# Background weight quantisation: schedule, output ring, and the order of quantised stores against the FFN chunk loads

A Trainium2 kernel in raw Bass for eight cores, reviewed for correctness before it was run.

## The reference

~~~python
import numpy as np
import jax
import jax.numpy as jnp
def _softmax(x, axis=-1):
    return jax.nn.softmax(x, axis=axis)
def _gelu(x):
    return jax.nn.gelu(x, approximate=True)
def _silu(x):
    return jax.nn.silu(x)
def _sigmoid(x):
    return jax.nn.sigmoid(x)
def _layernorm(x, axis=-1, eps=1e-5):
    m = jnp.mean(x, axis=axis, keepdims=True)
    v = jnp.var(x, axis=axis, keepdims=True)
    return (x - m) / jnp.sqrt(v + eps)
def _scatter_add(tgt, idx, src, axis=0):
    return tgt.at[idx].add(src)
def _segment_sum(src, seg, n):
    return jax.ops.segment_sum(src, seg, n)
kernel_name = 'mk_seq_postln_d1_jaxref_1024_fc5a3f'
def setup_inputs(seed: int = 0):
    np.random.seed(seed)
    _w = jnp.asarray
    def _L0_attn_setup():
        import jax, jax.numpy as jnp
        import numpy as np
        NUM_HEADS = 16
        key = jax.random.key(seed)
        ks = jax.random.split(key, 9)
        B, L, D = (8, 1024, 1024)
        H, dk, dv = (NUM_HEADS, 64, 64)
        s = 0.02
        return {'x': jax.random.normal(ks[0], (B, L, D), dtype=jnp.float32), 'Wq': jax.random.normal(ks[1], (D, H * dk), dtype=jnp.float32) * s, 'bq': jax.random.normal(ks[2], (H * dk,), dtype=jnp.float32) * s, 'Wk': jax.random.normal(ks[3], (D, H * dk), dtype=jnp.float32) * s, 'bk': jax.random.normal(ks[4], (H * dk,), dtype=jnp.float32) * s, 'Wv': jax.random.normal(ks[5], (D, H * dv), dtype=jnp.float32) * s, 'bv': jax.random.normal(ks[6], (H * dv,), dtype=jnp.float32) * s, 'Wo': jax.random.normal(ks[7], (H * dv, D), dtype=jnp.float32) * s, 'bo': jax.random.normal(ks[8], (D,), dtype=jnp.float32) * s}
    _L0_attn_in = _L0_attn_setup()
    def _L0_ffn_setup():
        import jax, jax.numpy as jnp
        import numpy as np
        EPS = 1e-05
        def _quantize(W):
            gamma = jnp.mean(jnp.abs(W))
            return jnp.clip(jnp.round(W / (gamma + EPS)), -1.0, 1.0)
        key = jax.random.key(seed)
        k_x, k_w1, k_b1, k_w2, k_b2 = jax.random.split(key, 5)
        n_embd = 1024
        d_ff = 4 * n_embd
        B, S = (4, 4096)
        bound1 = 1.0 / np.sqrt(n_embd)
        bound2 = 1.0 / np.sqrt(d_ff)
        x = jax.random.normal(k_x, (B, S, n_embd), dtype=jnp.float32)
        W1 = jax.random.uniform(k_w1, (d_ff, n_embd), jnp.float32, -bound1, bound1)
        b1 = jax.random.uniform(k_b1, (d_ff,), jnp.float32, -bound1, bound1)
        W2 = jax.random.uniform(k_w2, (n_embd, d_ff), jnp.float32, -bound2, bound2)
        b2 = jax.random.uniform(k_b2, (n_embd,), jnp.float32, -bound2, bound2)
        return {'x': x, 'W1': W1, 'b1': b1, 'W2': W2, 'b2': b2}
    _L0_ffn_in = _L0_ffn_setup()
    _d = {
        "L0_attn_x": _L0_attn_in["x"],
        "L0_attn_Wq": _L0_attn_in["Wq"],
        "L0_attn_bq": _L0_attn_in["bq"],
        "L0_attn_Wk": _L0_attn_in["Wk"],
        "L0_attn_bk": _L0_attn_in["bk"],
        "L0_attn_Wv": _L0_attn_in["Wv"],
        "L0_attn_bv": _L0_attn_in["bv"],
        "L0_attn_Wo": _L0_attn_in["Wo"],
        "L0_attn_bo": _L0_attn_in["bo"],
        "L0_ffn_W1": _L0_ffn_in["W1"],
        "L0_ffn_b1": _L0_ffn_in["b1"],
        "L0_ffn_W2": _L0_ffn_in["W2"],
        "L0_ffn_b2": _L0_ffn_in["b2"],
    }
    _x0 = _d["L0_attn_x"]
    _d["L0_attn_x"] = jax.random.normal(jax.random.fold_in(jax.random.key(seed), 1), (2, 8192, 1024), dtype=_x0.dtype)
    del _x0
    return _d
def reference(L0_attn_x, L0_attn_Wq, L0_attn_bq, L0_attn_Wk, L0_attn_bk, L0_attn_Wv, L0_attn_bv, L0_attn_Wo, L0_attn_bo, L0_ffn_W1, L0_ffn_b1, L0_ffn_W2, L0_ffn_b2):
    def _L0_attn_ref(x, Wq, bq, Wk, bk, Wv, bv, Wo, bo):
        import jax, jax.numpy as jnp
        import numpy as np
        NUM_HEADS = 16
        B, L, D = x.shape
        H = NUM_HEADS
        scale = 1.0 / jnp.sqrt(jnp.asarray(D, jnp.float32))
        Q = (x @ Wq + bq) * scale
        K = (x @ Wk + bk) * scale
        V = x @ Wv + bv
        dk = Q.shape[-1] // H
        dv = V.shape[-1] // H
        Qr = jnp.transpose(Q.reshape(B * H, dk, L), (0, 2, 1))
        Kr = K.reshape(B * H, dk, L)
        w = jnp.matmul(Qr, Kr)
        w = jax.nn.softmax(w.astype(jnp.float32), axis=-1).astype(w.dtype)
        Vr = jnp.transpose(V.reshape(B * H, dv, L), (0, 2, 1))
        a = jnp.matmul(w, Vr).reshape(B, L, D)
        return a @ Wo + bo
    def _L0_ffn_ref(x, W1, b1, W2, b2):
        import jax, jax.numpy as jnp
        import numpy as np
        EPS = 1e-05
        def _quantize(W):
            gamma = jnp.mean(jnp.abs(W))
            return jnp.clip(jnp.round(W / (gamma + EPS)), -1.0, 1.0)
        Wq1 = _quantize(W1)
        Wq2 = _quantize(W2)
        h = jax.nn.relu(jnp.einsum('bsd,fd->bsf', x, Wq1) + b1)
        out = jnp.einsum('bsf,df->bsd', h, Wq2) + b2
        return out
    x = L0_attn_x
    x = _layernorm(x + _L0_attn_ref(x, L0_attn_Wq, L0_attn_bq, L0_attn_Wk, L0_attn_bk, L0_attn_Wv, L0_attn_bv, L0_attn_Wo, L0_attn_bo), axis=-1)
    x = _layernorm(x + _L0_ffn_ref(x, L0_ffn_W1, L0_ffn_b1, L0_ffn_W2, L0_ffn_b2), axis=-1)
    return x
~~~

## The kernel before

This version passed the check below.

~~~python
import numpy as np
import concourse.bass as bass
import concourse.mybir as mybir
from concourse.bass_utils import run_bass_kernel_spmd
from contextlib import ExitStack
F32 = mybir.dt.float32
BF16 = mybir.dt.bfloat16
AF = mybir.ActivationFunctionType
ALU = mybir.AluOpType
AX = mybir.AxisListType
AP = bass.AP
NB = 4
NP = 8
STEPS = 64
HSTEPS = NP * STEPS
TOTAL = NB * HSTEPS
DRAIN = 3
PTR = 8
QR = 3
WR = 6
CR = 3
O_AT = 25
SOFT_SCALE = float(2.0 ** -10)
LN_EPS = 1e-5
QN = 4096 * 1024
RECS = 8
NORM_LAG = 3
LN_GAP = 13
def slots_of(group):
    return 64 if group[0] == "f2" else 16
def ffn_groups(h):
    return ([("o", h, t) for t in range(4)] + [("f1", h, i) for i in range(16)]
            + [("f2", h, i) for i in range(4)])
PRO = ([("k", 0, m) for m in range(4)] + [("q", 0, 0)] + [("v", 0, f) for f in range(4)])
HEADS = [[("q", 0, m) for m in range(1, 4)] + [("k", h, m) for h in range(1, 4) for m in range(4)]
         + [("v", h, f) for h in range(1, 4) for f in range(4)]
         + [("q", h, m) for h in range(1, 4) for m in range(4)]] + [ffn_groups(h) for h in range(3)]
ATT = [g for head in HEADS for g in head]
TAIL = ffn_groups(3)
GROUPS = PRO + ATT + TAIL
GIDX = {g: i for i, g in enumerate(GROUPS)}
NPRO, NATT = len(PRO), len(PRO) + len(ATT)
def value_units(s):
    out = []
    for p in ((s - 3) // STEPS - 1, (s - 3) // STEPS):
        r = s - STEPS * p
        if not (0 <= p < NB * NP and 5 <= r <= STEPS + 2):
            continue
        if r < 7:
            out += [(p, 0, r - 5), (p, 1, r - 5)]
        else:
            g, second = (r - 3) // 2, (r - 3) % 2
            out.append((p, g, (g + 1 + second) % 2))
    return out
def value_count(p, g):
    return 2 * (32 * p + g) + 2 + (g == 0)
def is_switch(group, k):
    return k % 8 == 4 if group[0] == "f2" else k == 8
def plan():
    at = {}
    for h in range(NB):
        need = sum(slots_of(g) for g in HEADS[h])
        first = HSTEPS * h + (O_AT if h else 1)
        rate = need / (HSTEPS - (O_AT + LN_GAP + 8 if h else 16)) + 0.03
        s, credit, free = first, 0.0, 0
        for g in HEADS[h]:
            G, n = GIDX[g], slots_of(g)
            if g == ("f1", h - 1, 0):
                free = max(free, s + LN_GAP)
            at[G] = []
            while len(at[G]) < n:
                r = s % STEPS
                top = 0 if r in (5, 6) else 3 if r in (3, 4) else 2
                credit = min(credit + rate, 4.0)
                k = 0
                while s >= free and k < top and credit >= 1 and len(at[G]) < n:
                    if len(at[G]) == n - 1 and r in (1, 2, 3):
                        break
                    if k > 0 and is_switch(g, len(at[G])):
                        break
                    at[G].append(s)
                    k += 1
                    credit -= 1
                if len(at[G]) == n:
                    free = s + 2
                s += 1
        assert s <= HSTEPS * (h + 1) - 2, (h, s)
    return at
FILL_AT = plan()
FILL = [0] * (TOTAL + DRAIN)
for steps in FILL_AT.values():
    for one in steps:
        FILL[one] += 1
ENDS = {FILL_AT[G][-1]: G for G in range(NPRO, NATT)}
def bank(G):
    if G < NPRO:
        return G % 3, G - 3
    if G < NATT:
        return 0, (G - 1 if G > NPRO else 6)
    i = G - NATT
    return i % 3, (G - 3 if i >= 3 else G - 1 if i == 0 else -1)
def side_plan():
    ends = set(ENDS)
    norm, prep = {}, {}
    def is_free(s, long):
        return not (s in norm or s in ends or s - 1 in ends or s + 1 in ends or long and s + 2 in ends
                    or s % STEPS in (1, 2, 3) or long and s % STEPS == 0)
    for p in range(NB * NP - 1):
        s = STEPS * (p + 1) + 4
        for k in range(RECS + 2):
            while not is_free(s, False):
                s += 1
            norm[s] = (p, k)
            s += 1
    s = 6
    for i in range(128):
        if i in (32, 64):
            s += 14
        while not is_free(s, i >= 64) or i >= 64 and s + 1 in norm:
            s += 1
        prep[s] = i
        s += 4
    return norm, prep
NORM, PREP = side_plan()
NORMED = {p: s for s, (p, k) in NORM.items() if k == RECS + 1}
assert all(NORMED[NP * h - 1] < HSTEPS * h + O_AT for h in range(1, NB))
THR_AT = {s: i // 32 for s, i in PREP.items() if i in (31, 63)}
QUANT_END = [next(s for s, i in PREP.items() if i == n) for n in (95, 127)]
def chunk_group(c):
    h, i = c // 48, c % 48
    if i < 16:
        return GIDX["f1", h, i], True
    return GIDX["f2", h, (i - 16) // 8], (i - 16) % 8 == 7
def chunk_inc(c):
    return sum(1 for k in range(c + 1) if not chunk_group(k)[1])
CHUNK_INC = [chunk_inc(c) for c in range(48 * NB)]
STAGED = [g for g in PRO + ATT if g[0] == "q" or (g[0] in "kv" and g[1] >= 1)]
SIDX = {g: i for i, g in enumerate(STAGED)}
def staged_count(n, ring):
    return sum(32 if STAGED[k][0] == "q" else 16 for k in range(n + 1) if k % ring == n % ring)
SR = 3
KV_AT = 22
def build_nc():
    nc = bass.Bass("TRN2", target_bir_lowering=False)
    def dram(name, shape, dtype=F32, kind="ExternalInput"):
        return nc.dram_tensor(name, shape, dtype, kind=kind)
    xh = dram("x", [2048, 1024])
    xth = dram("xT", [NB, 128, 4096])
    wh = {k: dram(n, [128, 8192]) for k, n in (("q", "Wq"), ("k", "Wk"), ("v", "Wv"), ("o", "Wo"))}
    bqh, bkh, boh, b2h = (dram(n, [1024]) for n in ("bq", "bk", "bo", "b2"))
    bvh, b1h = dram("bv", [128, 8]), dram("b1", [128, 32])
    w1h, w2h = dram("W1", [16, 128, 2048]), dram("W2", [16, 128, 2048])
    yh = dram("y", [2048, 1024], kind="ExternalOutput")
    wq1h = dram("wq1", [16, 128, 2048], BF16, "Internal")
    wq2h = dram("wq2", [16, 128, 2048], BF16, "Internal")
    qsh = dram("qs", [NB, 64, 8192], BF16, "Internal")
    ksh = dram("ks", [NB, 128, 4096], BF16, "Internal")
    vsh = dram("vs", [NB, 128, 4096], BF16, "Internal")
    gscrh = dram("gscr", [256], F32, "Internal")
    off = [16512]
    def alloc(name, shape, dtype):
        at = off[0]
        nbytes = shape[-1] * (2 if dtype == BF16 else 4)
        off[0] = at + ((nbytes + 31) // 32) * 32
        assert off[0] <= 229344, f"sbuf overflow at {name}: {off[0]}"
        return nc.alloc_sbuf_tensor_at(name, shape, dtype, offset=at)
    K = alloc("K", [128, 4096], BF16)
    V = alloc("V", [128, 8192], BF16)
    Q = alloc("Q", [128, QR * 1024], BF16)
    PT = alloc("PT", [128, PTR * 1024], BF16)
    o_sb = alloc("o_sb", [128, 1024], F32)
    rec = alloc("rec", [64, 1024], F32)
    A2 = alloc("A2", [128, 4096], BF16)
    x1 = alloc("x1", [128, 4096], F32)
    bo_bc = alloc("bo_bc", [128, 1024], F32)
    b2_bc = alloc("b2_bc", [128, 1024], F32)
    stg = alloc("stg", [128, SR * 1024], BF16)
    Wch = alloc("Wch", [128, CR * 1024], F32)
    tq = alloc("tq", [128, 1024], BF16)
    qout = alloc("qout", [128, 2048], BF16)
    b1c = alloc("b1c", [128, 32], F32)
    bvc = alloc("bvc", [128, 8], F32)
    gcol = alloc("gcol", [128, 64], F32)
    gacc = alloc("gacc", [128, 2], F32)
    grow = alloc("grow", [128, 128], F32)
    gsum = alloc("gsum", [128, 2], F32)
    thr = alloc("thr", [128, 4], F32)
    stats = alloc("stats", [128, 12], F32)
    mv = alloc("mv", [128, 8], F32)
    rstd = alloc("rstd", [128, 4], F32)
    vareps = alloc("vareps", [128, 1], F32)
    mhalf = alloc("mhalf", [128, 1], F32)
    warm = alloc("warm", [1, 16], F32)
    A0 = off[0]
    W = {"k": alloc("Wk_sb", [128, 8192], BF16), "v": alloc("Wv_sb", [128, 8192], BF16)}
    C0 = off[0]
    W["q"] = alloc("Wq_sb", [128, 8192], BF16)
    xT = [alloc(f"xT{i}", [128, 4096], BF16) for i in range(3)]
    bk_bc = alloc("bk_bc", [128, 1024], F32)
    bq_bc = alloc("bq_bc", [128, 1024], F32)
    off[0] = A0
    Wo = alloc("Wo_sb", [128, 8192], BF16)
    ring = [alloc(f"ring{i}", [128, 2048], BF16) for i in range(4)]
    assert off[0] == C0
    ring += [alloc(f"ring{i}", [128, 2048], BF16) for i in range(4, 6)]
    hT = alloc("hT", [128, 16384], BF16)
    x1T = alloc("x1T", [128, 4096], BF16)
    x1bf = [alloc(f"x1bf{i}", [128, 1024], BF16) for i in range(2)]
    with ExitStack() as es:
        E = es.enter_context
        psS = E(nc.psum_tensor("psS", [128, 2048], F32))
        psO = E(nc.psum_tensor("psO", [128, 1024], F32))
        psF = E(nc.psum_tensor("psF", [128, 1024], F32))
        def sem(name):
            return E(nc.semaphore(name))
        sW = {k: sem(f"sW{k}") for k in "kqvo"}
        sXT = [sem(f"sXT{i}") for i in range(3)]
        sBias, sBias2 = sem("sBias"), sem("sBias2")
        sStg = [sem(f"sStg{i}") for i in range(SR)]
        sQ = [sem(f"sQ{i}") for i in range(QR)]
        sK = [sem(f"sK{i}") for i in range(4)]
        sV = [sem(f"sV{i}") for i in range(4)]
        sRing = [sem(f"sRing{i}") for i in range(WR)]
        sWch = [sem(f"sWch{i}") for i in range(CR)]
        sQw = [sem(f"sQw{i}") for i in range(2)]
        sGs, sGr = sem("sGs"), sem("sGr")
        sX1 = [sem(f"sX1{i}") for i in range(4)]
        sY = [sem(f"sY{i}") for i in range(4)]
        sX1T = [sem(f"sX1T{i}") for i in range(2)]
        pS, pV, pF, pW, pX = sem("pS"), sem("pV"), sem("pF"), sem("pW"), sem("pX")
        aExp = sem("aExp")
        vInit, vEv, vO, vRec, vMul = sem("vInit"), sem("vEv"), sem("vO"), sem("vRec"), sem("vMul")
        vPrep, vGacc, vX1bf, vLn1, vY = sem("vPrep"), sem("vGacc"), sem("vX1bf"), sem("vLn1"), sem("vY")
        vMv, vOwn = sem("vMv"), sem("vOwn")
        gInit, gBo, gB2, gVar, gRstd = sem("gInit"), sem("gBo"), sem("gB2"), sem("gVar"), sem("gRstd")
        blk = E(nc.Block())
        def out_banks(G):
            i = bank(G)[0]
            if i == 0:
                return psF[:, 0:512], psF[:, 512:1024]
            at = (i - 1) * 1024
            return psS[:, at:at + 512], psS[:, at + 512:at + 1024]
        @blk.gpsimd
        def _(e):
            def load_xt(h):
                e.dma_start(xT[h % 3][:, :], AP(xth, h * 524288, [[4096, 128], [1, 4096]])
                            ).then_inc(sXT[h % 3], 16)
            def load_w(k):
                e.dma_start(W[k][:, :], wh[k].ap()[:, :]).then_inc(sW[k], 16)
            e.memset(mhalf[:, :], -0.5).then_inc(gInit, 1)
            load_xt(0)
            load_w("k")
            load_w("q")
            load_w("v")
            load_xt(1)
            load_xt(2)
            def load_x1(h, t):
                if h > 0:
                    e.wait_ge(sY[t], 16 * h)
                e.dma_start(x1[:, t * 1024:t * 1024 + 1024],
                            AP(xh, (h * 512 + t * 128) * 1024, [[1024, 128], [1, 1024]])).then_inc(sX1[t], 16)
            def add_bo(h, t):
                e.wait_ge(sX1[t], 16 * (h + 1))
                e.tensor_tensor(x1[:, t * 1024:t * 1024 + 1024], x1[:, t * 1024:t * 1024 + 1024],
                                bo_bc[:, :], ALU.add).then_inc(gBo, 1)
            def add_b2(h, t):
                e.wait_ge(vLn1, 4 * h + t + 1)
                e.tensor_tensor(x1[:, t * 1024:t * 1024 + 1024], x1[:, t * 1024:t * 1024 + 1024],
                                b2_bc[:, :], ALU.add).then_inc(gB2, 1)
            def inverse_std(t):
                inverse[0] += 1
                e.wait_ge(vMv, inverse[0])
                if inverse[0] > 1:
                    e.wait_ge(gRstd, inverse[0] - 1)
                e.tensor_scalar(vareps[:, :], mv[:, 2 * t + 1:2 * t + 2], LN_EPS, None, ALU.add).then_inc(gVar, 1)
                e.wait_ge(gVar, inverse[0])
                e.tensor_tensor(rstd[:, t:t + 1], vareps[:, :], mhalf[:, :], ALU.pow).then_inc(gRstd, 1)
            inverse = [0]
            e.wait_ge(gInit, 1)
            e.wait_ge(sBias2, 2 * 16)
            for s in range(TOTAL):
                if s in ENDS and GROUPS[ENDS[s]][0] == "o":
                    inverse_std(GROUPS[ENDS[s]][2])
                if s in ENDS and GROUPS[ENDS[s]][0] == "f2" and GROUPS[ENDS[s]][2] % 2 == 1:
                    inverse_std(GROUPS[ENDS[s]][2] - 1)
                    inverse_std(GROUPS[ENDS[s]][2])
                if s in ENDS:
                    kind, h, i = GROUPS[ENDS[s]]
                    if (kind, h, i) == ("q", 0, 3):
                        e.wait_ge(pF, ENDS[s] + 1)
                        load_xt(3)
                    if (kind, h, i) == ("k", 3, 3):
                        e.wait_ge(pF, ENDS[s] + 1)
                        e.dma_start(Wo[:, :], wh["o"].ap()[:, :]).then_inc(sW["o"], 16)
                        for t in range(4):
                            load_x1(0, t)
                        for t in range(4):
                            add_bo(0, t)
                    if kind == "o":
                        add_b2(h, i)
                    if kind == "f2" and i % 2 == 1:
                        load_x1(h + 1, i - 1)
                        load_x1(h + 1, i)
                        add_bo(h + 1, i - 1)
                        add_bo(h + 1, i)
            for t in range(4):
                inverse_std(t)
                add_b2(NB - 1, t)
            for t in range(4):
                inverse_std(t)
        @blk.sync
        def _(e):
            e.dma_start(bk_bc[:, :], AP(bkh, 0, [[0, 128], [1, 1024]])).then_inc(sBias, 16)
            e.dma_start(bq_bc[:, :], AP(bqh, 0, [[0, 128], [1, 1024]])).then_inc(sBias, 16)
            e.dma_start(bvc[:, :], bvh.ap()[:, :]).then_inc(sBias, 16)
            e.dma_start(b1c[:, :], b1h.ap()[:, :]).then_inc(sBias, 16)
            def store_stage(G):
                kind, h, m = GROUPS[G]
                e.wait_ge(vEv, 2 * G + 2)
                n = SIDX[kind, h, m]
                at = (n % SR) * 1024
                if kind == "v":
                    e.dma_start(AP(vsh, h * 524288 + m * 1024, [[4096, 128], [1, 1024]]),
                                stg[:, at:at + 1024]).then_inc(sStg[n % SR], 16)
                    return
                if kind == "k":
                    e.dma_start(AP(ksh, h * 524288 + m * 1024, [[4096, 128], [1, 1024]]),
                                stg[:, at:at + 1024]).then_inc(sStg[n % SR], 16)
                    return
                for par in range(2):
                    e.dma_start(AP(qsh, h * 524288 + (2 * m + par) * 1024, [[8192, 64], [1, 1024]]),
                                stg[64 * par:64 * par + 64, at:at + 1024]).then_inc(sStg[n % SR], 16)
            def load_q(p):
                h, j = p // NP, p % NP
                n = SIDX["q", h, j // 2]
                e.wait_ge(sStg[n % SR], staged_count(n, SR))
                if p >= QR:
                    e.wait_ge(pS, STEPS * (p - QR + 1))
                for par in range(2):
                    e.dma_start(Q[64 * par:64 * par + 64, (p % QR) * 1024:(p % QR) * 1024 + 1024],
                                AP(qsh, h * 524288 + j * 1024, [[8192, 64], [1, 1024]])).then_inc(sQ[p % QR], 16)
            def load_kv(h, m):
                p = NP * h - 1
                if m == 0:
                    for kind in "kv":
                        for i in range(4):
                            n = SIDX[kind, h, i]
                            e.wait_ge(sStg[n % SR], staged_count(n, SR))
                e.wait_ge(pS, STEPS * p + 16 * m + 16)
                e.dma_start(K[:, m * 1024:m * 1024 + 1024],
                            AP(ksh, h * 524288 + m * 1024, [[4096, 128], [1, 1024]])).then_inc(sK[m], 16)
                e.wait_ge(pV, value_count(p, 8 * m + 7))
                for j in (2 * m, 2 * m + 1):
                    e.dma_start(AP(V, j * 1024, [[8192, 128], [128, 8], [1, 64]]),
                                AP(vsh, h * 524288 + j * 64, [[4096, 128], [512, 8], [1, 64]])).then_inc(sV[m], 16)
            def load_chunk(c):
                if c >= WR:
                    G, ends = chunk_group(c - WR)
                    if ends:
                        e.wait_ge(pF, G + 1)
                    else:
                        e.wait_ge(pW, CHUNK_INC[c - WR])
                else:
                    e.wait_ge(pF, GIDX["q", 3, 3] + 1)
                i = c % 48
                if i < 16:
                    e.dma_start(ring[c % WR][:, :], AP(wq1h, i * 262144, [[2048, 128], [1, 2048]])
                                ).then_inc(sRing[c % WR], 16)
                else:
                    e.dma_start(ring[c % WR][:, :], AP(wq2h, (i % 16) * 262144, [[2048, 128], [1, 2048]])
                                ).then_inc(sRing[c % WR], 16)
            def prep_load(i):
                if i >= CR:
                    e.wait_ge(vPrep, i - CR + 1)
                src = w1h if i % 64 < 32 else w2h
                e.dma_start(Wch[:, (i % CR) * 1024:(i % CR) * 1024 + 1024],
                            AP(src, (i % 32 // 2) * 262144 + (i % 2) * 1024, [[2048, 128], [1, 1024]])
                            ).then_inc(sWch[i % CR], 16)
            def prep_store(i):
                e.wait_ge(vPrep, i + 1)
                dst = wq1h if i % 64 < 32 else wq2h
                e.dma_start(AP(dst, (i % 32 // 2) * 262144 + (i % 2) * 1024, [[2048, 128], [1, 1024]]),
                            qout[:, (i % 2) * 1024:(i % 2) * 1024 + 1024]).then_inc(sQw[i % 2], 16)
            def threshold(w):
                e.wait_ge(vGacc, w + 1)
                e.dma_start(AP(gscrh, 128 * w, [[1, 128], [1, 1]]), gacc[:, w:w + 1]).then_inc(sGs, 16)
                e.wait_ge(sGs, 16 * (w + 1))
                e.dma_start(grow[:, :], AP(gscrh, 128 * w, [[0, 128], [1, 128]])).then_inc(sGr, 16)
            def transpose_x1(h, t):
                e.wait_ge(vX1bf, 4 * h + t + 1)
                e.dma_start_transpose(AP(x1T, t * 128, [[4096, 128], [512, 8], [1, 128]]),
                                      x1bf[t % 2][:, :]).then_inc(sX1T[t % 2], 16)
            def store_y(h, t):
                e.wait_ge(vY, 4 * h + t + 1)
                e.dma_start(AP(yh, (h * 512 + t * 128) * 1024, [[1024, 128], [1, 1024]]),
                            x1[:, t * 1024:t * 1024 + 1024]).then_inc(sY[t], 16)
            store_stage(GIDX["q", 0, 0])
            load_q(0)
            load_q(1)
            e.wait_ge(pS, 1)
            e.dma_start(bo_bc[:, :], AP(boh, 0, [[0, 128], [1, 1024]])).then_inc(sBias2, 16)
            e.dma_start(b2_bc[:, :], AP(b2h, 0, [[0, 128], [1, 1024]])).then_inc(sBias2, 16)
            for i in range(CR):
                prep_load(i)
            chunk = 0
            for s in range(TOTAL):
                if s in ENDS:
                    G = ENDS[s]
                    kind, h, i = GROUPS[G]
                    if (kind, h, i) in SIDX:
                        store_stage(G)
                    if kind == "o":
                        transpose_x1(h, i)
                    if kind == "f2" and i % 2 == 1:
                        store_y(h, i - 1)
                        store_y(h, i)
                if s in PREP:
                    i = PREP[s]
                    if i + CR < 128:
                        prep_load(i + CR)
                    if i >= 64:
                        prep_store(i)
                if s in THR_AT:
                    threshold(THR_AT[s])
                if s % STEPS == 20 and 2 <= s // STEPS + 1 < NB * NP:
                    load_q(s // STEPS + 1)
                if (s - KV_AT) % 16 == 0 and KV_AT <= (s + STEPS) % HSTEPS < KV_AT + STEPS:
                    h = (s + STEPS) // HSTEPS
                    if 1 <= h < NB:
                        load_kv(h, ((s + STEPS) % HSTEPS - KV_AT) // 16)
                while chunk < 48 * NB:
                    if chunk >= WR:
                        G, ends = chunk_group(chunk - WR)
                        if G >= NATT:
                            break
                        i = (chunk - WR) % 48
                        last = FILL_AT[G][15 if i < 16 else (i - 16) % 8 * 8 + 7]
                    else:
                        last = ENDS_OF["q", 3, 3]
                    if max(last, QUANT_END[0 if chunk < 16 else 1]) > s:
                        break
                    if 16 <= chunk < 48:
                        e.wait_ge(sQw[0], 16 * 32)
                        e.wait_ge(sQw[1], 16 * 32)
                    elif chunk < 16:
                        e.wait_ge(sQw[0], 16 * 16)
                        e.wait_ge(sQw[1], 16 * 16)
                    load_chunk(chunk)
                    chunk += 1
            for t in range(4):
                transpose_x1(NB - 1, t)
            while chunk < 48 * NB:
                load_chunk(chunk)
                chunk += 1
            for t in range(4):
                store_y(NB - 1, t)
            for t in range(4):
                e.wait_ge(sY[t], 16 * NB)
        @blk.tensor
        def _(e):
            def group_wait(G, second):
                prev = bank(G)[1]
                if prev >= 0:
                    e.wait_ge(vEv, 2 * prev + 1 + second)
            def proj_operands(G, tile, kc, lo, hi):
                kind, h, i = GROUPS[G]
                w, x = W[kind], xT[h % 3]
                if kind == "v":
                    at = kc * 1024 + (2 * i + tile) * 128
                    return w[lo:hi, at:at + 128], x[lo:hi, kc * 512:kc * 512 + 512]
                at = kc * 1024 + tile * 512
                return x[lo:hi, kc * 512 + i * 128:kc * 512 + i * 128 + 128], w[lo:hi, at:at + 512]
            def out_operands(G, tile, m, lo, hi):
                t, at = GROUPS[G][2], m * 1024 + tile * 512
                return A2[lo:hi, m * 512 + t * 128:m * 512 + t * 128 + 128], Wo[lo:hi, at:at + 512]
            def ffn1_operands(G, tile, kc, lo, hi):
                _, h, i = GROUPS[G]
                at = tile * 1024 + kc * 128
                return ring[(48 * h + i) % WR][lo:hi, at:at + 128], x1T[lo:hi, kc * 512:kc * 512 + 512]
            def ffn2_operands(G, tile, oc, lo, hi):
                _, h, i = GROUPS[G]
                c = 48 * h + 16 + 8 * i + oc // 4
                at = oc * 512 + (i // 2 * 2 + tile) * 128
                return hT[lo:hi, at:at + 128], ring[c % WR][lo:hi, (oc % 4) * 512:(oc % 4) * 512 + 512]
            OPERANDS = {"k": proj_operands, "q": proj_operands, "v": proj_operands, "o": out_operands,
                        "f1": ffn1_operands, "f2": ffn2_operands}
            def group_inputs(G):
                kind, h, i = GROUPS[G]
                if kind in "kqv" and (i == 0 or G == NPRO):
                    e.wait_ge(sXT[h % 3], 16 * (h // 3 + 1))
                    e.wait_ge(sW[kind], 16)
                if kind == "o":
                    if i == 0:
                        e.wait_ge(sW["o"], 16)
                    e.wait_ge(vMul, 2 * (NP * h + 2 * i + 2))
                if kind == "f1":
                    if i == 0:
                        e.wait_ge(sX1T[0], 32 * (h + 1))
                        e.wait_ge(sX1T[1], 32 * (h + 1))
                    c = 48 * h + i
                    e.wait_ge(sRing[c % WR], 16 * (c // WR + 1))
                if kind == "f2" and i == 0:
                    e.wait_ge(vEv, 2 * G)
            def chunk_input(G, oc):
                _, h, i = GROUPS[G]
                c = 48 * h + 16 + 8 * i + oc // 4
                e.wait_ge(sRing[c % WR], 16 * (c // WR + 1))
            switches = [0]
            def filler_slots(G):
                kind = GROUPS[G][0]
                n = slots_of(GROUPS[G])
                X, Y = out_banks(G)
                def one(tile, kc, upper, out):
                    lo = 64 * upper
                    st, mv_ = OPERANDS[kind](G, tile, kc, lo, lo + 64)
                    first = k == 0
                    return e.matmul(out, st, mv_, start=first, stop=(k == n - 1), tile_position=(lo, 0))
                group_inputs(G)
                for k in range(n):
                    if kind == "f2":
                        c, u = k // 8, k % 8
                        kc, side = 4 * c + u % 4, (u // 4 + c) % 2
                        if u == 0:
                            chunk_input(G, kc)
                    else:
                        kc, side = k % 8, k // 8
                    if is_switch(GROUPS[G], k):
                        e.wait_ge(pX, switches[0])
                    if side == 0:
                        if k == 0:
                            group_wait(G, 0)
                        one(0, kc, 0, X)
                        if k == 0:
                            group_wait(G, 1)
                        last = one(1, kc, 1, Y)
                    else:
                        one(0, kc, 1, X)
                        last = one(1, kc, 0, Y)
                    if k == n - 1:
                        last.then_inc(pF, 1)
                    elif is_switch(GROUPS[G], k + 1):
                        switches[0] += 1
                        last.then_inc(pX, 1)
                    elif kind == "f2" and k % 8 == 7:
                        last.then_inc(pW, 1)
                    yield
            def whole_group(G):
                kind = GROUPS[G][0]
                n = slots_of(GROUPS[G]) // 2
                X, Y = out_banks(G)
                group_inputs(G)
                for kc in range(n):
                    if kind == "f2" and kc % 4 == 0:
                        chunk_input(G, kc)
                    for tile, out in enumerate((X, Y)):
                        if kc == 0:
                            group_wait(G, tile)
                        st, mv_ = OPERANDS[kind](G, tile, kc, 0, 128)
                        mm = e.matmul(out, st, mv_, start=(kc == 0), stop=(kc == n - 1))
                    if kc == n - 1:
                        mm.then_inc(pF, 1)
                    elif kind == "f2" and kc % 4 == 3:
                        mm.then_inc(pW, 1)
            def filler():
                for G in range(NPRO, NATT):
                    yield from filler_slots(G)
            def scores(s):
                p, r = s // STEPS, s % STEPS
                h, g, half = p // NP, r // 2, r % 2
                if r == 0:
                    e.wait_ge(sQ[p % QR], 32 * (p // QR + 1))
                if p % NP == 0 and h >= 1 and r % 16 == 0:
                    e.wait_ge(sK[r // 16], 16 * h)
                if s == 0:
                    e.wait_ge(vEv, 2 * NPRO)
                if s >= 2:
                    e.wait_ge(aExp, s - 1)
                at, q = (s % 2) * 1024, (p % QR) * 1024 + half * 512
                e.matmul(psS[:, at:at + 512], K[0:64, g * 128:g * 128 + 128], Q[0:64, q:q + 512],
                         start=True, stop=True, tile_position=(0, 0))
                e.matmul(psS[:, at + 512:at + 1024], K[64:128, g * 128:g * 128 + 128], Q[64:128, q:q + 512],
                         start=True, stop=True, tile_position=(64, 0)).then_inc(pS, 1)
            side_now, done_units = [0], [0]
            def values(p, g, side):
                h, m, fb = p // NP, g // 8, g % 8
                if g == 0 and side == 0:
                    if p >= 1:
                        e.wait_ge(vO, p)
                if p % NP == 0 and h >= 1 and fb == 0:
                    e.wait_ge(sV[m], 32 * h)
                if p == NB * NP - 1 and g >= 30:
                    e.wait_ge(aExp, STEPS * p + 2 * g + 2)
                if side != side_now[0]:
                    e.wait_ge(pV, done_units[0])
                    side_now[0] = side
                def one(half, odd, upper):
                    lo = 64 * upper
                    v = ((2 * m + odd) * 8 + fb) * 128
                    at = ((2 * g + half) % PTR) * 1024 + odd * 512
                    return e.matmul(psO[:, half * 512:half * 512 + 512],
                                    V[lo:lo + 64, v:v + 128], PT[lo:lo + 64, at:at + 512], start=(g == 0 and side == 0 and odd == 0),
                                    stop=(g == 31 and side == 1 and odd == 1), tile_position=(lo, 0))
                for odd in range(2):
                    one(0, odd, side)
                    last = one(1, odd, 1 - side)
                last.then_inc(pV, 1)
                done_units[0] += 1
            for G in range(NPRO):
                whole_group(G)
            fill = filler()
            for s in range(TOTAL + DRAIN):
                if s < TOTAL:
                    scores(s)
                for _ in range(FILL[s]):
                    next(fill)
                for p, g, side in value_units(s):
                    values(p, g, side)
            for _ in fill:
                pass
            for G in range(NATT, len(GROUPS)):
                whole_group(G)
        @blk.scalar
        def _(e):
            e.wait_ge(vInit, 1)
            e.activation(warm[0:1, 8:16], warm[0:1, 0:8], AF.Exp)
            for s in range(TOTAL):
                e.wait_ge(pS, s + 1)
                if s >= PTR:
                    e.wait_ge(pV, value_count((s - PTR) // STEPS, (s - PTR) % STEPS // 2))
                e.activation(PT[:, (s % PTR) * 1024:(s % PTR) * 1024 + 1024],
                             psS[:, (s % 2) * 1024:(s % 2) * 1024 + 1024], AF.Exp, scale=SOFT_SCALE
                             ).then_inc(aExp, 1)
        @blk.vector
        def _(e):
            own = [0]
            def done(ins):
                own[0] += 1
                ins.then_inc(vOwn, 1)
                e.wait_ge(vOwn, own[0])
            e.memset(warm[0:1, 0:8], 0.0).then_inc(vInit, 1)
            e.memset(AP(V, 64, [[8192, 128], [128, 64], [1, 64]]), 1.0)
            def evacuate(G):
                kind, h, i = GROUPS[G]
                X, Y = out_banks(G)
                e.wait_ge(pF, G + 1)
                for tile, ps in enumerate((X, Y)):
                    if kind in "kqv":
                        n, at = SIDX.get((kind, h, i)), i * 1024 + tile * 512
                        if n is None:
                            dst = (K[:, at:at + 512] if kind == "k" else
                                   AP(V, (2 * i + tile) * 128, [[8192, 128], [1024, 8], [1, 64]]))
                        else:
                            if n >= SR and tile == 0:
                                e.wait_ge(sStg[n % SR], staged_count(n - SR, SR))
                            dst = stg[:, (n % SR) * 1024 + tile * 512:(n % SR) * 1024 + tile * 512 + 512]
                        if kind == "v":
                            ins = e.tensor_scalar(dst, ps, bvc[:, 2 * i + tile:2 * i + tile + 1], None, ALU.add)
                        else:
                            bias = bk_bc if kind == "k" else bq_bc
                            ins = e.tensor_tensor(dst, ps, bias[:, tile * 512:tile * 512 + 512], ALU.add)
                    elif kind == "o":
                        if tile == 0:
                            e.wait_ge(gBo, 4 * h + i + 1)
                        at = i * 1024 + tile * 512
                        ins = e.tensor_tensor(x1[:, at:at + 512], ps, x1[:, at:at + 512], ALU.add)
                    elif kind == "f1":
                        oc = 2 * i + tile
                        ins = e.tensor_scalar(hT[:, oc * 512:oc * 512 + 512], ps, b1c[:, oc:oc + 1], 0.0,
                                              ALU.add, ALU.max)
                    else:
                        t = i // 2 * 2 + tile
                        if i % 2 == 0:
                            e.wait_ge(gB2, 4 * h + t + 1)
                        at = t * 1024 + (i % 2) * 512
                        ins = e.tensor_tensor(x1[:, at:at + 512], ps, x1[:, at:at + 512], ALU.add)
                    ins.then_inc(vEv, 1)
                if kind == "o":
                    moments(G, i)
                if kind == "f2" and i % 2 == 1:
                    moments(G, i - 1)
                    moments(G, i)
            def moments(G, t):
                e.wait_ge(vEv, 2 * G + 2)
                e.bn_stats(stats[:, 0:6], x1[:, t * 1024:t * 1024 + 512])
                done(e.bn_stats(stats[:, 6:12], x1[:, t * 1024 + 512:t * 1024 + 1024]))
                e.bn_aggr(mv[:, 2 * t:2 * t + 2], stats[:, :]).then_inc(vMv, 1)
                moved[0] += 1
                e.wait_ge(vMv, moved[0])
            moved, normed = [0], [0]
            def norm1(h, t):
                normed[0] += 1
                e.wait_ge(gRstd, normed[0])
                k = 2 * h + t // 2
                if k >= 1:
                    e.wait_ge(sX1T[t % 2], 16 * k)
                x = x1[:, t * 1024:t * 1024 + 1024]
                e.tensor_scalar(x1bf[t % 2][:, :], x, mv[:, 2 * t:2 * t + 1], rstd[:, t:t + 1],
                                ALU.subtract, ALU.mult).then_inc(vX1bf, 1)
                e.wait_ge(vX1bf, 4 * h + t + 1)
                e.tensor_scalar(x, x, mv[:, 2 * t:2 * t + 1], rstd[:, t:t + 1],
                                ALU.subtract, ALU.mult).then_inc(vLn1, 1)
            def norm2(h, t):
                normed[0] += 1
                e.wait_ge(gRstd, normed[0])
                x = x1[:, t * 1024:t * 1024 + 1024]
                e.tensor_scalar(x, x, mv[:, 2 * t:2 * t + 1], rstd[:, t:t + 1],
                                ALU.subtract, ALU.mult).then_inc(vY, 1)
            def normalize(G):
                kind, h, i = GROUPS[G]
                if kind == "o":
                    norm1(h, i)
                elif kind == "f2" and i % 2 == 1:
                    norm2(h, i - 1)
                    norm2(h, i)
            def prepare(i):
                c = (i % CR) * 1024
                q = (i % 2) * 1024
                e.wait_ge(sWch[i % CR], 16 * (i // CR + 1))
                if i < 64:
                    e.reduce_sum(gcol[:, i:i + 1], Wch[:, c:c + 1024], AX.X, apply_absolute_value=True
                                 ).then_inc(vPrep, 1)
                    if i % 32 == 31:
                        w = i // 32
                        e.wait_ge(vPrep, i + 1)
                        e.reduce_sum(gacc[:, w:w + 1], gcol[:, 32 * w:32 * w + 32], AX.X).then_inc(vGacc, 1)
                    return
                w = i % 64 // 32
                e.wait_ge(vPrep, i)
                if i >= 66:
                    e.wait_ge(sQw[i % 2], 16 * ((i - 64) // 2))
                done(e.tensor_scalar(tq[:, :], Wch[:, c:c + 1024], thr[:, 2 * w + 1:2 * w + 2], None, ALU.is_lt))
                e.scalar_tensor_tensor(qout[:, q:q + 1024], Wch[:, c:c + 1024], thr[:, 2 * w:2 * w + 1], tq[:, :],
                                       ALU.is_gt, ALU.subtract).then_inc(vPrep, 1)
            def threshold(w):
                e.wait_ge(sGr, 16 * (w + 1))
                done(e.reduce_sum(gsum[:, w:w + 1], grow[:, :], AX.X))
                c1, c2 = 0.5 / QN, 0.5 * LN_EPS
                e.tensor_scalar(thr[:, 2 * w:2 * w + 1], gsum[:, w:w + 1], c1, c2, ALU.mult, ALU.add)
                done(e.tensor_scalar(thr[:, 2 * w + 1:2 * w + 2], gsum[:, w:w + 1], -c1, -c2, ALU.mult, ALU.add))
            def take_sums(p):
                e.wait_ge(pV, STEPS * (p + 1))
                if p >= 1:
                    e.wait_ge(vMul, 2 * p)
                e.tensor_copy(o_sb[:, 0:512], psO[:, 0:512])
                e.tensor_copy(o_sb[:, 512:1024], psO[:, 512:1024]).then_inc(vO, 1)
            def invert(p, k):
                if k == 0:
                    e.wait_ge(vO, p + 1)
                c = k * (1024 // RECS)
                e.reciprocal(rec[:, c:c + 1024 // RECS], o_sb[64:128, c:c + 1024 // RECS]).then_inc(vRec, 1)
            def divide(p, par):
                if par == 0:
                    e.wait_ge(vRec, RECS * (p + 1))
                e.tensor_tensor(AP(A2, par * 64 * 4096 + (p % NP) * 64, [[4096, 64], [512, 8], [1, 64]]),
                                AP(o_sb, par, [[1024, 64], [2, 8], [16, 64]]),
                                AP(rec, par, [[1024, 64], [2, 8], [16, 64]]), ALU.mult).then_inc(vMul, 1)
            def normalize_queries(p, k):
                if k < RECS:
                    invert(p, k)
                else:
                    divide(p, k - RECS)
            e.wait_ge(sBias, 4 * 16)
            for G in range(NPRO):
                evacuate(G)
            thr_due = {}
            for s in range(TOTAL):
                p, r = s // STEPS - 1, s % STEPS
                if s in ENDS:
                    evacuate(ENDS[s])
                if s - NORM_LAG in ENDS:
                    normalize(ENDS[s - NORM_LAG])
                if r == 2 and p >= 0:
                    take_sums(p)
                if s in NORM:
                    normalize_queries(*NORM[s])
                if s in PREP:
                    prepare(PREP[s])
                    if s in THR_AT:
                        thr_due[s + 11] = THR_AT[s]
                if s in thr_due:
                    threshold(thr_due[s])
            p = NB * NP - 1
            take_sums(p)
            for k in range(RECS + 2):
                normalize_queries(p, k)
            for G in range(NATT, len(GROUPS)):
                evacuate(G)
                normalize(G)
    return nc
ENDS_OF = {GROUPS[G]: s for s, G in ENDS.items()}
def kernel(L0_attn_x, L0_attn_Wq, L0_attn_bq, L0_attn_Wk, L0_attn_bk,
           L0_attn_Wv, L0_attn_bv, L0_attn_Wo, L0_attn_bo,
           L0_ffn_W1, L0_ffn_b1, L0_ffn_W2, L0_ffn_b2):
    def f32(a):
        return np.ascontiguousarray(np.asarray(a, dtype=np.float32))
    def rows(w):
        return f32(f32(w).reshape(8, 128, 1024).transpose(1, 0, 2).reshape(128, 8192))
    x = f32(L0_attn_x).reshape(16384, 1024)
    com = dict(
        Wq=rows(L0_attn_Wq), Wk=rows(L0_attn_Wk), Wv=rows(L0_attn_Wv), Wo=rows(L0_attn_Wo),
        bq=f32(L0_attn_bq), bk=f32(L0_attn_bk), bo=f32(L0_attn_bo), b2=f32(L0_ffn_b2),
        bv=f32(f32(L0_attn_bv).reshape(8, 128).T), b1=f32(f32(L0_ffn_b1).reshape(32, 128).T),
        W1=f32(f32(L0_ffn_W1).reshape(16, 2, 128, 8, 128).transpose(0, 4, 1, 3, 2).reshape(16, 128, 2048)),
        W2=f32(f32(L0_ffn_W2).reshape(2, 512, 8, 4, 128).transpose(0, 2, 4, 3, 1).reshape(16, 128, 2048)),
    )
    nc = build_nc()
    in_maps = []
    for c in range(8):
        xc = x[c * 2048:(c + 1) * 2048]
        xt = xc.reshape(NB, 64, 8, 8, 128).transpose(0, 4, 3, 2, 1).reshape(NB, 128, 4096)
        in_maps.append(dict(com, x=f32(xc), xT=f32(xt)))
    res = run_bass_kernel_spmd(nc, in_maps, core_ids=list(range(8)))
    out = np.concatenate([np.asarray(r["y"], np.float32) for r in res.results], axis=0)
    return out.reshape(2, 8192, 1024)
~~~

## The change

The FFN weights are quantised to ternary values in the background of attention, and the change spreads that work more evenly. The two fixed pauses around the thresholds are replaced by a longer lag (`THR_LAG = 30`), quantising steps are spaced by 6, and `qout` becomes a ring of four slots so the vector engine rarely waits for a store. Each FFN weight chunk is loaded as soon as its own two halves have reached DRAM, instead of after a whole matrix is done.

~~~diff
--- before.py
+++ after.py
@@ -18,8 +18,10 @@
 PTR = 8
 QR = 3
 WR = 6
 CR = 3
+OR = 4
+THR_LAG = 30
 O_AT = 25
 SOFT_SCALE = float(2.0 ** -10)
 LN_EPS = 1e-5
 QN = 4096 * 1024
@@ -113,20 +115,18 @@
             norm[s] = (p, k)
             s += 1
     s = 6
     for i in range(128):
-        if i in (32, 64):
-            s += 14
         while not is_free(s, i >= 64) or i >= 64 and s + 1 in norm:
             s += 1
         prep[s] = i
-        s += 4
+        s += 4 if i < 64 else 6
     return norm, prep
 NORM, PREP = side_plan()
 NORMED = {p: s for s, (p, k) in NORM.items() if k == RECS + 1}
 assert all(NORMED[NP * h - 1] < HSTEPS * h + O_AT for h in range(1, NB))
 THR_AT = {s: i // 32 for s, i in PREP.items() if i in (31, 63)}
-QUANT_END = [next(s for s, i in PREP.items() if i == n) for n in (95, 127)]
+QUANT_AT = {i - 64: s for s, i in PREP.items() if i >= 64}
 def chunk_group(c):
     h, i = c // 48, c % 48
     if i < 16:
         return GIDX["f1", h, i], True
@@ -176,9 +176,9 @@
     b2_bc = alloc("b2_bc", [128, 1024], F32)
     stg = alloc("stg", [128, SR * 1024], BF16)
     Wch = alloc("Wch", [128, CR * 1024], F32)
     tq = alloc("tq", [128, 1024], BF16)
-    qout = alloc("qout", [128, 2048], BF16)
+    qout = alloc("qout", [128, OR * 1024], BF16)
     b1c = alloc("b1c", [128, 32], F32)
     bvc = alloc("bvc", [128, 8], F32)
     gcol = alloc("gcol", [128, 64], F32)
     gacc = alloc("gacc", [128, 2], F32)
@@ -205,8 +205,9 @@
     ring += [alloc(f"ring{i}", [128, 2048], BF16) for i in range(4, 6)]
     hT = alloc("hT", [128, 16384], BF16)
     x1T = alloc("x1T", [128, 4096], BF16)
     x1bf = [alloc(f"x1bf{i}", [128, 1024], BF16) for i in range(2)]
+    print('END',off[0],229344, A0)
     with ExitStack() as es:
         E = es.enter_context
         psS = E(nc.psum_tensor("psS", [128, 2048], F32))
         psO = E(nc.psum_tensor("psO", [128, 1024], F32))
@@ -221,9 +222,9 @@
         sK = [sem(f"sK{i}") for i in range(4)]
         sV = [sem(f"sV{i}") for i in range(4)]
         sRing = [sem(f"sRing{i}") for i in range(WR)]
         sWch = [sem(f"sWch{i}") for i in range(CR)]
-        sQw = [sem(f"sQw{i}") for i in range(2)]
+        sQw = [sem(f"sQw{i}") for i in range(OR)]
         sGs, sGr = sem("sGs"), sem("sGr")
         sX1 = [sem(f"sX1{i}") for i in range(4)]
         sY = [sem(f"sY{i}") for i in range(4)]
         sX1T = [sem(f"sX1T{i}") for i in range(2)]
@@ -379,9 +380,9 @@
             def prep_store(i):
                 e.wait_ge(vPrep, i + 1)
                 dst = wq1h if i % 64 < 32 else wq2h
                 e.dma_start(AP(dst, (i % 32 // 2) * 262144 + (i % 2) * 1024, [[2048, 128], [1, 1024]]),
-                            qout[:, (i % 2) * 1024:(i % 2) * 1024 + 1024]).then_inc(sQw[i % 2], 16)
+                            qout[:, (i % OR) * 1024:(i % OR) * 1024 + 1024]).then_inc(sQw[i % OR], 16)
             def threshold(w):
                 e.wait_ge(vGacc, w + 1)
                 e.dma_start(AP(gscrh, 128 * w, [[1, 128], [1, 1]]), gacc[:, w:w + 1]).then_inc(sGs, 16)
                 e.wait_ge(sGs, 16 * (w + 1))
@@ -436,16 +437,12 @@
                         i = (chunk - WR) % 48
                         last = FILL_AT[G][15 if i < 16 else (i - 16) % 8 * 8 + 7]
                     else:
                         last = ENDS_OF["q", 3, 3]
-                    if max(last, QUANT_END[0 if chunk < 16 else 1]) > s:
+                    if max(last, QUANT_AT[2 * chunk + 1] if chunk < 32 else 0) > s:
                         break
-                    if 16 <= chunk < 48:
-                        e.wait_ge(sQw[0], 16 * 32)
-                        e.wait_ge(sQw[1], 16 * 32)
-                    elif chunk < 16:
-                        e.wait_ge(sQw[0], 16 * 16)
-                        e.wait_ge(sQw[1], 16 * 16)
+                    for n in (2 * chunk, 2 * chunk + 1) if chunk < 32 else ():
+                        e.wait_ge(sQw[n % OR], 16 * (n // OR + 1))
                     load_chunk(chunk)
                     chunk += 1
             for t in range(4):
                 transpose_x1(NB - 1, t)
@@ -713,9 +710,9 @@
                     norm2(h, i - 1)
                     norm2(h, i)
             def prepare(i):
                 c = (i % CR) * 1024
-                q = (i % 2) * 1024
+                q = (i % OR) * 1024
                 e.wait_ge(sWch[i % CR], 16 * (i // CR + 1))
                 if i < 64:
                     e.reduce_sum(gcol[:, i:i + 1], Wch[:, c:c + 1024], AX.X, apply_absolute_value=True
                                  ).then_inc(vPrep, 1)
@@ -725,10 +722,10 @@
                         e.reduce_sum(gacc[:, w:w + 1], gcol[:, 32 * w:32 * w + 32], AX.X).then_inc(vGacc, 1)
                     return
                 w = i % 64 // 32
                 e.wait_ge(vPrep, i)
-                if i >= 66:
-                    e.wait_ge(sQw[i % 2], 16 * ((i - 64) // 2))
+                if i >= 64 + OR:
+                    e.wait_ge(sQw[i % OR], 16 * ((i - 64) // OR))
                 done(e.tensor_scalar(tq[:, :], Wch[:, c:c + 1024], thr[:, 2 * w + 1:2 * w + 2], None, ALU.is_lt))
                 e.scalar_tensor_tensor(qout[:, q:q + 1024], Wch[:, c:c + 1024], thr[:, 2 * w:2 * w + 1], tq[:, :],
                                        ALU.is_gt, ALU.subtract).then_inc(vPrep, 1)
             def threshold(w):
@@ -775,9 +772,9 @@
                     normalize_queries(*NORM[s])
                 if s in PREP:
                     prepare(PREP[s])
                     if s in THR_AT:
-                        thr_due[s + 11] = THR_AT[s]
+                        thr_due[s + THR_LAG] = THR_AT[s]
                 if s in thr_due:
                     threshold(thr_due[s])
             p = NB * NP - 1
             take_sums(p)
~~~

## The check

The check is the build for the chip, then a run in the instruction-level simulator with its race detector on. The run must end, and the outputs must be finite and agree with the reference within bounds. The ways it can end:

A. it passes
B. a data race: two accesses to the same memory (SBUF, PSUM or DRAM) that nothing orders, a PSUM bank conflict among them
C. a semaphore race: a wait that different increments can meet, or an increment or clear that is not ordered with a wait and can change what the wait sees
D. deadlock or hang: instructions wait on each other for ever, whether the build finds the cycle, the simulator stops, or the run times out
E. NaN or inf turns up in an output or on the way
F. wrong values: finite, but they differ from the reference by more than the check allows
G. a read of memory that was never written or still holds another tile's data, or an access out of bounds
H. the build refuses the kernel: no space, an operand or instruction that the hardware rules do not allow, or a check of the builder such as low-precision accumulation
I. the chip stops the program with an error

## The review, before the run

**Chunk gate against first use (deadlock).** This is the largest risk. Sync loads chunk c only at a step no earlier than `QUANT_AT[2 * chunk + 1]`. If PE needed the chunk at an earlier step, PE would stop, the vector engine would stop at a later `take_sums`, and `prepare` would never run.

Working `plan()` through by hand, head 0 runs at a rate of 1.288 and ("q",3,3) ends at step 492. Head 1 runs at 1.266 from step 537. Its "o" groups end at 549, 562, 574 and 588. The f1 groups start at 602, 614, 627 and so on up to 793. f2 group 0 starts at 806 and f2 group 1 at 857.

In `side_plan()`, i=31 falls at 165, i=63 at 345 and i=64 at 353.

| Chunk | Second half prepared | First use by PE |
|---|---|---|
| 0 | 359 | 602 |
| 15 | 620 | 793 |
| 16 | 633 | 806 |
| 24 | 767 | 857 |
| 28 | 824 | 881 |
| 30 | 858 | 893 |
| 31 | 870 | 900 |

The gap narrows because f2 takes a chunk about every 6 steps, while two halves take about 16. It is still 30 steps at chunk 31. Chunks from 32 on reload data that is already stored. Every gate opens before the use.

**Sync blocking on itself.** In one iteration `prep_store(i)` comes before the chunk loop, so each `e.wait_ge(sQw[n % OR], ...)` follows the issue of its store. A "transpose_x1" at an "o" end holds sync until vector step e+3. A `prepare` in that gap needs load i and store i-4, both issued at earlier PREP steps. No cycle exists.

**sQw counts.** Since 64 % 4 = 0, the slot of prep i is n % 4 with n = i - 64. The wait for store n is 16*(n//4+1). The vector reuse wait, `16 * ((i - 64) // OR)`, equals the count after store n-4. Store n+4 is issued after `vPrep`, which follows that vector wait. Increments on one semaphore therefore never overlap, and a late sync wait on an older count is unambiguous. The Trainium skill's DMA page ("DMA: Bandwidth & Descriptors") warns about two transfers in flight sharing a semaphore; that does not occur here.

**DRAM wq1/wq2.** Loads now overlap stores, but only of other chunks. Prep n writes half n%2 of chunk n//2, and each chunk owns 262144 elements. For c in 16..31 the W2 block is c-16, stored by n = 32+2(c-16) = 2c, so the formula holds for both matrices. Chunks 32 to 47 are covered by the waits at 16 to 31, made earlier on the same engine.

**Ring memory.** `ring` aliases Wv and Wq. Chunks 0 to 5 may now load at step 492, but `load_chunk` still waits `pF` for ("q",3,3), the last reader of those weights. Reuse from chunk 6 on keeps the `pW`/`pF` waits.

**Thresholds.** `thr_due` fires at 195 and 375. The first use of w=0 is at 353 and of w=1 at 627 (i=96). `grow` is overwritten only after `vGacc` reaches 2, after step 345, in vector order behind the reduction at 195.

**Wch and tq.** `prep_load` still waits `vPrep` for the slot's last reader. `prepare` waits `vPrep >= i` before writing `tq` again.

**Space.** `qout` grows by 4096 bytes. A0 becomes 134528, C0 is 167296 in both layouts, and the end is 220544, below 229344. `x1T` still lies exactly over `bk_bc` and `bq_bc` and starts on a 32-byte boundary. There are 71 semaphores.

**Python and numerics.** `QUANT_AT` has keys 0 to 63 and is read only up to 63. The conditional tuple in the `for` parses as meant. The added `print` has no effect on the program. The arithmetic and the PSUM use are unchanged.

**Least trust.** The step distance for chunks 28 to 31. Nothing asserts it, and a spacing of 7 or 8 would endanger it. With 6 it holds.

Chances: A 0.92, B 0.02, C 0.015, D 0.03, E 0.002, F 0.005, G 0.003, H 0.004, I 0.001.
Forecast: A.

## The result

The version passed the check.

## An earlier try

An earlier version of this change deadlocked:

~~~text
DeadlockException: Deadlock detected!
simulate(): machine quiescent with 5 timeline(s) still parked — deadlock:
  core 0 I-144: parked on SemWait { wait: SyncWait { sync_type: semaphore, id: 164, ant_name: Some("vMv"), wait_mode: sem_ge_imm, wait_value: Some(5), wait_reg: None }, receive_overhead_ns: 8 }
  core 0 I-25118: parked on SemWait { wait: SyncWait { sync_type: semaphore, id: 148, ant_name: Some("pS"), wait_mode: sem_ge_imm, wait_value: Some(604), wait_reg: None }, receive_overhead_ns: 4 }
  core 0 I-30160: parked on SemWait { wait: SyncWait { sync_type: semaphore, id: 150, ant_name: Some("pF"), wait_mode: sem_ge_imm, wait_value: Some(53), wait_reg: None }, receive_overhead_ns: 11 }
  core 0 I-7932: parked on SemWait { wait: SyncWait { sync_type: semaphore, id: 123, ant_name: Some("sRing0"), wait_mode: sem_ge_imm, wait_value: Some(16), wait_reg: None }, receive_overhead_ns: 12 }
  core 0 I-797: parked on SemWait { wait: SyncWait { sync_type: semaphore, id: 159, ant_name: Some("vPrep"), wait_mode: sem_ge_imm, wait_value: Some(95), wait_reg: None }, receive_overhead_ns: 0 }
  Core 0: SP waits for DVE, DVE waits for PE, PE waits for SP.
[cut]
~~~

From that version to this one:

~~~diff
--- before.py
+++ after.py
@@ -125,7 +125,7 @@
 NORMED = {p: s for s, (p, k) in NORM.items() if k == RECS + 1}
 assert all(NORMED[NP * h - 1] < HSTEPS * h + O_AT for h in range(1, NB))
 THR_AT = {s: i // 32 for s, i in PREP.items() if i in (31, 63)}
-QUANT_END = [next(s for s, i in PREP.items() if i == n) for n in (95, 127)]
+QUANT_AT = {i - 64: s for s, i in PREP.items() if i >= 64}
 def chunk_group(c):
     h, i = c // 48, c % 48
     if i < 16:
@@ -438,14 +438,10 @@
                         last = FILL_AT[G][15 if i < 16 else (i - 16) % 8 * 8 + 7]
                     else:
                         last = ENDS_OF["q", 3, 3]
-                    if max(last, QUANT_END[0 if chunk < 16 else 1]) > s:
+                    if max(last, QUANT_AT[2 * chunk + 1] if chunk < 32 else 0) > s:
                         break
-                    if 16 <= chunk < 48:
-                        for i in range(OR):
-                            e.wait_ge(sQw[i], 16 * (64 // OR))
-                    elif chunk < 16:
-                        for i in range(OR):
-                            e.wait_ge(sQw[i], 16 * (32 // OR))
+                    for n in (2 * chunk, 2 * chunk + 1) if chunk < 32 else ():
+                        e.wait_ge(sQw[n % OR], 16 * (n // OR + 1))
                     load_chunk(chunk)
                     chunk += 1
             for t in range(4):
~~~

## Which parts matter

Each of these was run through the same check:

- the change without its part at lines 225 to 383 (from `sQw = [sem(f"sQw{i}") for i in range(2)]`) of the kernel before: was refused by the build ("IndexError: list index out of range /   line 803, in kernel: nc = build_nc() /   line 312, in build_nc: @blk.sync")
- the change without its part at lines 729 to 779 (from `if i >= 66:`) of the kernel before: deadlocked ("DeadlockException: Deadlock detected! / simulate(): machine quiescent with 5 timeline(s) still parked — deadlock: /   core 0 I-117: parked on SemWait { wait: SyncWait { sync_type: semaphore, id: 164, ant_name: Some("vMv"), wait_mode: sem_ge_imm, wait_value: Some(1), wait_reg: None }, receive_overhead_ns: 8 }")

## Why

The version passed. The runs shown bear most directly on when a chunk load may be issued compared with when PE needs the chunk.

**Chunk gate.** Sync runs its own loop over `s` and inside that loop loads a chunk only once `max(last, QUANT_AT[2 * chunk + 1] if chunk < 32 else 0) > s` is false. The earlier try used `QUANT_END`, so chunk 0 waited for the step of prep 95, about step 620 by the review's count. PE first needs chunk 0 at step 602. The printed parks match this. The wait `pS` 604 is the scalar engine at s = 603, so PE had issued its scores through step 602. `sRing0` 16 is PE's wait in `group_inputs` for chunk 0. `pF` 53 is the vector engine's `evacuate` of G = 52. Counting `GROUPS`, 9 are in `PRO`, 39 in `HEADS[0]` and 4 are "o", so 52 is ("f1", 0, 0).

In code order the cycle is as follows. PE waits for sync's load of chunk 0. Sync sits before that load, at the `PREP` entry for i = 94, where `prep_load(97)` comes first and waits `vPrep` 95. The vector engine raises `vPrep` to 95 in `prepare(94)`, which stands after `evacuate(52)`. That call waits for a group PE cannot finish without chunk 0.

In this version chunk 0's gate is prep 65, near step 359, joined with the end of ("q", 3, 3) near 492. Both come before 602. The review's smallest margin is 30 steps, at chunk 31. The old gate for chunks 16 to 31 was prep 127, near 870 against a use at 806. By that count it would also have been too late, but that was not run separately.

**Order of store and load in DRAM.** Loading chunks early rests on the waits per store that replace the coarse waits: `e.wait_ge(sQw[n % OR], 16 * (n // OR + 1))` for n = 2c and 2c+1. Store n, made by prep n + 64, writes half n % 2 of chunk n // 2, so both halves have landed. Chunks 32 to 47 reread W2 blocks after those waits, on the same engine.

**The `qout` ring.** Six places must agree: the size of `qout`, the semaphore list, the store's slot and semaphore, `q` in `prepare`, the vector engine's reuse wait, and the chunk loads' waits on `sQw`. Leaving out the semaphore list and the store gave an `IndexError` at build.

Leaving out the part with the reuse wait deadlocked, and by count the reason is the following. With `sQw[i % 2]` and `16 * ((i - 64) // 2)`, i = 68 asks `sQw[0]` for 32. With four semaphores, `sQw[0]` is raised by preps 64 and 68, so only 16 can be present. Prep 68's own store needs `vPrep` 69, which the vector engine raises only after that wait. Pool parked on `vMv` 1 fits a stop before the first "o" group. The new wait, `16 * ((i - 64) // OR)`, asks for exactly store i-4.

**Not settled.** The part left out also put the threshold lag back to 11, and the vector engine's own park is not printed there. That its cause is the reuse wait is therefore a count from the code. A lag of 11 alone was not run. Neither was this version with a quantising spacing other than 6, and no run measured the late-chunk margins.

## On a chip

Nothing shown ran on a chip. The new store-to-load order rests in the code on waits for full multiples of 16, with at most one store in flight per `sQw` semaphore, which is the form the Trainium skill's page "DMA: Bandwidth & Descriptors" requires. Whether the spread-out schedule saves time on a chip is not shown.

## The review in hindsight

The forecast was right. The step that decided it was the table that set the `QUANT_AT` steps of seven chunks against PE's first use of them. The earlier try's parks agree with its start of 602 for f1, since the scalar engine waits for `pS` 604 while PE waits for chunk 0. The `sQw` paragraph also counted the reuse wait, and by the same count the version without that part cannot get past i = 68.

There is one small flaw. The review says that with a late gate "the vector engine would stop at a later `take_sums`". In the printed deadlock it stopped at `evacuate`, on `pF` 53. For chunk 0 the end of ("f1", 0, 0) comes before the next `take_sums`, which is at step 642. This does not change the forecast, but for that chunk the true holder is closer, so its gate has less room than `take_sums` would suggest.

## What to carry to other kernels

When background work is spread over more steps, recount every gate that waits for its end. List the producing step, the gating step and the first use for each piece, because a gate on the last piece can fall after the first use and close a cycle. When a ring changes size, check its buffer, its semaphores, its slot index, the store's increment, the reuse wait and every other wait on those semaphores together: here leaving one part at the old size gave a build error, and leaving out another gave a deadlock.
